# A change to a kernel

A Trainium2 kernel in raw Bass. Each change is traced through the code before it is run; then its result is given, and at the end why.

## The inputs

From the reference program:

~~~python
kernel_name = 'mk_macaron_d1_jaxref_r8_64c3c9'
_drawn_inputs = setup_inputs
def setup_inputs(seed: int=0):
    np.random.seed(seed)
    _w = jnp.asarray
    def _L0_attn_setup():
        import jax, jax.numpy as jnp
        import numpy as np
        import math
        DIM = 128
        HEADS = 16
        DIM_K = DIM // HEADS
        SEQ = 256
        def _rope_tables(seq_len, dim):
            pos = jnp.arange(seq_len, dtype=jnp.float32)[:, None]
            freqs = jnp.exp(jnp.arange(0, dim, 2, dtype=jnp.float32) * (-math.log(10000.0) / dim))
            ang = pos * freqs
            return (jnp.cos(ang), jnp.sin(ang))
        def _apply_rope(x, cos, sin):
            even = x[..., ::2]
            odd = x[..., 1::2]
            return jnp.concatenate([even * cos - odd * sin, even * sin + odd * cos], axis=-1)
        key = jax.random.key(seed)
        ks = jax.random.split(key, 6)
        B, S, D = (2, SEQ, DIM)
        scale = 1.0 / math.sqrt(D)
        return {'x': jax.random.normal(ks[0], (B, S, D), dtype=jnp.float32), 'wq': jax.random.normal(ks[1], (D, D), dtype=jnp.float32) * scale, 'wk': jax.random.normal(ks[2], (D, D), dtype=jnp.float32) * scale, 'wv': jax.random.normal(ks[3], (D, D), dtype=jnp.float32) * scale, 'wo_w': jax.random.normal(ks[4], (D, D), dtype=jnp.float32) * scale, 'wo_b': jax.random.normal(ks[5], (D,), dtype=jnp.float32) * 0.01}
    _L0_attn_in = _L0_attn_setup()
    def _L0_ffn_setup():
        import jax, jax.numpy as jnp
        import numpy as np
        E = 16
        K = 4
        B, S, H, I = (4, 128, 128, 256)
        key = jax.random.key(seed)
        k0, k1, k2, k3 = jax.random.split(key, 4)
        scale = 0.02
        return {'hidden_states': jax.random.normal(k0, (B, S, H), jnp.float32), 'router_w': jax.random.normal(k1, (H, E), jnp.float32) * scale, 'router_b': jnp.zeros((E,), jnp.float32), 'w1': jax.random.normal(k2, (E, H, I), jnp.float32) * scale, 'b1': jnp.zeros((E, I), jnp.float32), 'w2': jax.random.normal(k3, (E, I, H), jnp.float32) * scale, 'b2': jnp.zeros((E, H), jnp.float32)}
    _L0_ffn_in = _L0_ffn_setup()
    _d = {'L0_attn_x': _L0_attn_in['x'], 'L0_attn_wq': _L0_attn_in['wq'], 'L0_attn_wk': _L0_attn_in['wk'], 'L0_attn_wv': _L0_attn_in['wv'], 'L0_attn_wo_w': _L0_attn_in['wo_w'], 'L0_attn_wo_b': _L0_attn_in['wo_b'], 'L0_ffn_router_w': _L0_ffn_in['router_w'], 'L0_ffn_router_b': _L0_ffn_in['router_b'], 'L0_ffn_w1': _L0_ffn_in['w1'], 'L0_ffn_b1': _L0_ffn_in['b1'], 'L0_ffn_w2': _L0_ffn_in['w2'], 'L0_ffn_b2': _L0_ffn_in['b2']}
    _x0 = _d['L0_attn_x']
    _d['L0_attn_x'] = jax.random.normal(jax.random.fold_in(jax.random.key(seed), 1), (1, 2048, 128), dtype=_x0.dtype)
    del _x0
    return _d
def setup_inputs(seed=0):
    import zlib
    import numpy as np
    out = dict(_drawn_inputs(seed))
    spreads = {'L0_ffn_router_b': (0.0, 0.1), 'L0_ffn_b1': (0.0, 0.8), 'L0_ffn_b2': (0.0, 0.1)}
    factors = {'L0_attn_wo_b': 4.698, 'L0_ffn_w1': 2.998, 'L0_ffn_w2': 2.694}
    for name, (base, spread) in spreads.items():
        noise = np.random.default_rng([zlib.crc32(name.encode()), seed]).standard_normal(out[name].shape)
        drawn = base * np.exp(spread * noise) if base else spread * noise
        out[name] = jnp.asarray(drawn.astype(out[name].dtype))
    for name, factor in factors.items():
        out[name] = (out[name] * factor).astype(out[name].dtype)
    return out
~~~

## The kernel

This version passes the check below. Parts that the changes do not touch are left out, as marked.

~~~python
from contextlib import ExitStack
import concourse.bass as bass
from concourse import mybir
F32 = mybir.dt.float32
F32R = mybir.dt.float32r
ALU = mybir.AluOpType
ACT = mybir.ActivationFunctionType
AX_X = mybir.AxisListType.X
P = 128
SEQ = 2048
DIM = 128
NT = SEQ // P
BLK = 512
NB = SEQ // BLK
TPB = BLK // P
E = 16
TOPK = 4
INNER = 256
HALVES = INNER // P
UNITS = E * HALVES
TURN = 10
HEADS = 16
DK = DIM // HEADS
HG = 4
NG = HEADS // HG
QUAD = 32
ROW_M = 3 * DK
VW = DK + 1
EPS = 1e-5
SCALE = DK ** -0.5
def f32(ap):
    return ap.bitcast(F32)
# ... lines 33 to 60 left out
def inverse_deviation(nc, dve, chain, mv, var, small, sem_var, sem_sqrt):
# ... lines 62 to 64 left out
    chain.link(nc.vector.tensor_tensor(small[:, 2, :], small[:, 1, :], small[:, 1, :], ALU.mult))
    chain.link(nc.vector.tensor_tensor(small[:, 3, :], small[:, 2, :], var[:], ALU.mult))
    chain.link(nc.vector.tensor_scalar(small[:, 2, :], small[:, 3, :], -0.5, 1.5, ALU.mult, ALU.add))
    chain.link(nc.vector.tensor_tensor(small[:, 4, :], small[:, 2, :], small[:, 1, :], ALU.mult))
def normalize_block(nc, x_tok, mv, small, h_tok, b, sem_h):
    for t in range(b * TPB, (b + 1) * TPB):
        last = nc.vector.tensor_scalar(h_tok[:, t, :], x_tok[:, t, :], mv[:, t, 0:1], small[:, 4, t:t + 1],
                                       ALU.subtract, ALU.mult)
    last.then_inc(sem_h, 1)
def transpose_block(nc, bank, tok, b, ident, sem):
    for t in range(TPB):
        last = nc.tensor.transpose(bank[:, t * P:(t + 1) * P], tok[:, b * TPB + t, :], ident[:])
    last.then_inc(sem, 1)
def ffn_phase(nc, nm, dram, consts, x_tok, st, mv, weights, first, ahead=None):
    w1h, w1l, w2h, w2l, b2h, b2l, rw2 = weights
    ident, identr, onehot, b1, rb = (consts[n] for n in ("ident", "identr", "onehot", "b1", "rb"))
    with ExitStack() as ctx:
        def sb(name, shape, dt=F32):
            return ctx.enter_context(nc.sbuf_tensor(nm + name, shape, dt))
        def pb(name, shape):
            return ctx.enter_context(nc.psum_tensor(nm + name + "_ps", shape, F32))
        def sem(name):
            return ctx.enter_context(nc.semaphore(nm + name))
# ... lines 88 to 90 left out
        lg, ex, gt, eq, cs = (sb(n, [P, NT, E]) for n in ("lg", "ex", "gt", "eq", "cs"))
        first_e = sb("first_e", [P, NT, E])
        top8 = sb("top8", [P, NT, 8])
        tot, rtot = sb("tot", [P, NT]), sb("rtot", [P, NT])
        ct = sb("ct", [P, NT, E])
        c2 = sb("c2", [P, NT, P], F32R)
        c2T = sb("c2T", [P, SEQ], F32R)
# ... lines 98 to 100 left out
        h_tok = gc[:].rearrange("p a (t d) -> p (a t) d", d=DIM)
        yl = sb("y_or_logits", [P, SEQ])
        mv_b = sb("mv_b", [P, TPB, 2])
        warm = sb("warm", [P, 1])
        lT = yl[0:2 * E, :]
        yT = yl[:, 0:BLK]
# ... lines 107 to 113 stand in the diff
            w1f, w2f = sb("w1f", [P, E * INNER]), sb("w2f", [P, E * INNER])
            b2f, rwf = sb("b2f", [P, DIM]), sb("rwf", [P, E])
            s_x = [sem(f"x{b}") for b in range(NB)]
            s_small = sem("small_in")
            s_w = [[sem(f"w{m + 1}_{c}") for c in range(NCH)] for m in range(2)]
# ... lines 119 to 125 stand in the diff
        s_dve, s_act = sem("dve_chain"), sem("act_chain")
        s_var, s_sqrt, s_h = sem("var"), sem("sqrt"), sem("h_tok")
        s_tp, s_hh, s_hl = sem("h_transposed"), sem("hh"), sem("hl")
        s_lg, s_lm, s_ex, s_c2 = sem("logits"), sem("logits_less_max"), sem("exp"), sem("c2")
        s_ctp, s_c2T = sem("c2_transposed"), sem("c2T")
        s_mid, s_gelu, s_cb, s_gc = sem("mid"), sem("gelu"), sem("cb"), sem("gc")
        s_ghi, s_glo, s_down, s_acc = sem("gh"), sem("gl"), sem("down"), sem("acc_copied")
        s_yt, s_xn = sem("y_transposed"), sem("x_new")
        s_lt, s_ltc, s_init = sem("logits_T"), sem("logits_T_copied"), sem("init")
        s_stats, s_aggr, s_mv = sem("stats"), sem("aggregated"), sem("mean_var")
        SLOTS = 4
        block = ctx.enter_context(nc.Block())
        @block.sync
        def _(sp):
            if first:
                xv = dram["x"].rearrange("(t p) d -> p t d", p=P)
                for b in range(NB):
                    sp.dma_start(x_tok[:, b * TPB:(b + 1) * TPB, :], xv[:, b * TPB:(b + 1) * TPB, :]).then_inc(s_x[b], 16)
                epc = CH // INNER
                for c in range(NCH):
                    sp.dma_start(w1f[:, c * CH:(c + 1) * CH].rearrange("p (e i) -> p e i", i=INNER),
                                 dram["w1"][c * epc:(c + 1) * epc].rearrange("e p i -> p e i")).then_inc(s_w[0][c], 16)
                    sp.dma_start(w2f[:, c * CH:(c + 1) * CH].rearrange("p (e t h) -> p e t h", t=HALVES, h=DIM),
                                 dram["w2"][c * epc:(c + 1) * epc].rearrange("e (t p) h -> p e t h", p=P)).then_inc(s_w[1][c], 16)
                for dst, src in ((wqk[:], "wqk"), (wv[:], "wv"), (sel_in, "sel")):
                    sp.wait_ge(s_wlo, 2 * NCH)
                    sp.dma_start(dst, dram[src]).then_inc(s_ahead, 16)
                sp.wait_ge(s_ahead, 16 * 3)
            else:
                ov = dram["out"].rearrange("(t p) d -> p t d", p=P)
                for b in range(NB):
                    sp.wait_ge(s_xn, b + 1)
                    sp.dma_start(ov[:, b * TPB:(b + 1) * TPB, :], x_tok[:, b * TPB:(b + 1) * TPB, :]).then_inc(s_out, 16)
# ... lines 159 to 171 stand in the diff
                        if c == NCH - 1:
                            pool.wait_ge(s_w[m][c], 16)
                            nc.gpsimd.tensor_copy(hi[:, s], src[:, s]).then_inc(s_hi_last, 1)
                            pool.wait_ge(s_hi_last, m + 1)
                        else:
                            pool.wait_ge(s_hi, 2 + 2 * c + m + 1)
                        nc.gpsimd.tensor_tensor(dst[:, s], src[:, s], f32(hi[:, s]), ALU.subtract).then_inc(s_wlo, 1)
                pool.wait_ge(s_ahead, 16 * 3)
                nc.gpsimd.tensor_copy(sel[:], sel_in).then_inc(s_tables, 1)
        @block.scalar
        def _(act):
            if first:
                for dst, src in ((ident[:], "ident"), (b1[:], "b1"), (rb[:], "rb"), (b2f[:], "b2"), (rwf[:], "rw")):
                    act.dma_start(dst, dram[src]).then_inc(s_small, 16)
                act.dma_start(onehot_in, dram["onehot"]).then_inc(s_onehot, 16)
                act.wait_ge(s_small, 16 * 5)
                act.wait_ge(s_rw, 1)
                for dst, src in ((rw2[:, 0:E], rwf[:]), (b2h[:], b2f[:])):
                    nc.scalar.copy(dst, src).then_inc(s_hi, 1)
            act.wait_ge(s_var, 1)
            nc.scalar.activation(small[:, 0, :], var[:], ACT.Sqrt).then_inc(s_sqrt, 1)
            if first:
                def split_high(c):
                    for m, (dst, src) in enumerate(((w1h, w1f), (w2h, w2f))):
# ... lines 196 to 213 stand in the diff
            nc.scalar.activation(ex[:], lg[:], ACT.Exp).then_inc(s_ex, 1)
            if first:
                split_high(2)
            act.sem_inc(s_gelu, SLOTS)
            act.sem_inc(s_acc, 1)
            def gelu(b, u):
# ... lines 220 to 240 stand in the diff
            copy_acc(NB - 1)
        @block.vector
        def _(dve):
            ch = Chain(dve, s_dve)
            if first:
# ... lines 246 to 249 left out
            if first:
                dve.wait_ge(s_hi, 2)
                nc.vector.tensor_tensor(rw2[:, E:2 * E], rwf[:], f32(rw2[:, 0:E]), ALU.subtract).then_inc(s_small_lo, 1)
                nc.vector.tensor_tensor(b2l[:], b2f[:], f32(b2h[:]), ALU.subtract).then_inc(s_small_lo, 1)
            inverse_deviation(nc, dve, ch, mv, var, small, s_var, s_sqrt)
            normalize_block(nc, x_tok, mv, small, h_tok, 0, s_h)
            for b in range(NB):
                if b + 1 < NB:
                    normalize_block(nc, x_tok, mv, small, h_tok, b + 1, s_h)
# ... lines 259 to 261 left out
            dve.wait_ge(s_init, 2)
            ch.link(nc.vector.memset(first_e[:, :, 0:1], 0.0))
            dve.wait_ge(s_lg, 1)
            ch.link(nc.vector.tensor_reduce(lg[:], acc[:].rearrange("p (t s e) -> p t e s", s=2, e=E), AX_X, ALU.add))
# ... lines 266 to 268 left out
            thr = top8[:, :, TOPK - 1:TOPK].to_broadcast([P, NT, E])
            nc.vector.tensor_tensor(gt[:], lg[:], thr, ALU.is_gt)
            ch.link(nc.vector.tensor_tensor(eq[:], lg[:], thr, ALU.is_equal))
            nc.vector.tensor_tensor(lg[:], lg[:], top8[:, :, 0:1].to_broadcast([P, NT, E]),
                                    ALU.subtract).then_inc(s_lm, 1)
            flat = "p t e -> p (t e)"
            nc.vector.tensor_tensor_scan(cs[:].rearrange(flat), first_e[:].rearrange(flat), eq[:].rearrange(flat), 0.0,
                                         ALU.mult, ALU.add)
            ch.link(nc.vector.tensor_reduce(tot[:], gt[:], AX_X, ALU.add))
            ch.link(nc.vector.scalar_tensor_tensor(out=ct[:], in0=cs[:], scalar=-float(TOPK),
                                                   in1=tot[:].unsqueeze(2).to_broadcast([P, NT, E]),
                                                   op0=ALU.add, op1=ALU.add))
            ch.link(nc.vector.scalar_tensor_tensor(out=eq[:], in0=ct[:], scalar=0.0, in1=eq[:], op0=ALU.is_le, op1=ALU.mult))
            ch.link(nc.vector.tensor_tensor(gt[:], gt[:], eq[:], ALU.add))
            dve.wait_ge(s_ex, 1)
            ch.link(nc.vector.tensor_tensor(ex[:], ex[:], gt[:], ALU.mult))
            ch.link(nc.vector.tensor_reduce(tot[:], ex[:], AX_X, ALU.add))
            ch.link(nc.vector.reciprocal(rtot[:], tot[:]))
            ch.link(nc.vector.scalar_tensor_tensor(out=ct[:], in0=ex[:], scalar=0.5,
                                                   in1=rtot[:].unsqueeze(2).to_broadcast([P, NT, E]),
                                                   op0=ALU.mult, op1=ALU.mult))
            ch.link(nc.vector.tensor_copy(c2[:, :, 0:E], ct[:]))
            nc.vector.tensor_tensor(c2[:, :, E:2 * E], ct[:], f32(c2[:])[:, :, 0:E], ALU.subtract).then_inc(s_c2, 1)
            dve.sem_inc(s_glo, SLOTS)
            def gate(b, u):
                U = b * UNITS + u
                dve.wait_ge(s_gelu, U + 1 + SLOTS)
                dve.wait_ge(s_cb, b * E + u // HALVES + 1)
                dve.wait_ge(s_glo, U + 1)
                nc.vector.tensor_tensor(gc[:, u % 4, :], g[:, u % 2, :], cb[:, u // HALVES % 2, :],
                                        ALU.mult).then_inc(s_gc, 1)
# ... lines 300 to 336 left out
        def _(pe):
            if first:
                pe.wait_ge(s_small, 16 * 5)
            def transpose_h(b):
                pe.wait_ge(s_h, b + 1)
                transpose_block(nc, mid[:, b, :], h_tok, b, ident, s_tp)
            def logits(b):
                pe.wait_ge(s_hl, b + 1)
                if b >= 2:
                    pe.wait_ge(s_ltc, b - 1)
                s = slice(b * BLK, (b + 1) * BLK)
                nc.tensor.matmul(cb[:, b % 2, :], rw2[:], hh[:, s], start=True, stop=False)
                nc.tensor.matmul(cb[:, b % 2, :], rw2[:], hl[:, s], start=False, stop=True).then_inc(s_lt, 1)
            def logits_to_tokens(b):
                pe.wait_ge(s_ltc, b + 1)
                for t in range(b * TPB, (b + 1) * TPB):
                    last = nc.tensor.transpose(acc[:, t * 2 * E:(t + 1) * 2 * E], lT[:, t * P:(t + 1) * P],
                                               ident[0:2 * E, 0:2 * E])
# ... lines 355 to 358 left out
            if first:
# ... lines 360 to 367 left out
            def mids(b, u):
                e, half = u % UNITS // HALVES, u % HALVES
                U = b * UNITS + u
                if not (isinstance(U, int) and U < 4):
                    pe.wait_ge(s_gelu, U + 1)
                w = slice(e * INNER + half * P, e * INNER + (half + 1) * P)
                if first and u < UNITS and w.start % CH == 0:
                    pe.wait_ge(s_wlo, 2 * (w.start // CH) + 1)
                ts = bass.ts(b + u // UNITS, BLK)
# ... lines 377 to 379 left out
            def spread(b, e):
                G = b * E + e
                if not (isinstance(G, int) and G < 2):
                    pe.wait_ge(s_gc, 2 * G - 2)
                nc.tensor.matmul(cb[:, e % 2, :], onehot[:, e % E * P:(e % E + 1) * P], c2T[:, bass.ts(b + e // E, BLK)],
# ... lines 385 to 388 left out
            if first:
                pe.wait_ge(s_tables, 2)
            for b in range(NB):
                for t in range(TPB):
                    mm = nc.tensor.matmul(c2_banks[b][:, t * P:(t + 1) * P], c2[:, b * TPB + t, :], identr[:],
                                          start=True, stop=True)
                mm.then_inc(s_ctp, 1)
                if b in (1, 2):
                    pe.wait_ge(s_c2T, b)
                    spread(0, b - 1)
# ... lines 399 to 405 stand in the diff
                if not (last and u + LEAD >= UNITS):
                    mids(b, u + LEAD)
                    if (u + LEAD) % HALVES == 0:
# ... lines 409 to 414 stand in the diff
                pe.wait_ge(s_glo, b * UNITS + u + 1 + SLOTS)
                w = slice((e * HALVES + half) * DIM, (e * HALVES + half + 1) * DIM)
                if first and w.start % CH == 0:
                    pe.wait_ge(s_wlo, 2 * (w.start // CH) + 2)
                for n, (wp, gp) in enumerate(((w2h, gh), (w2h, gl), (w2l, gh))):
# ... lines 420 to 427 stand in the diff
                    mm = nc.tensor.transpose(aux[:, t * P:(t + 1) * P], yT[:, t * P:(t + 1) * P], ident[:])
                mm.then_inc(s_yt, 1)
            blocks_loop(pe, step)
            transpose_y(NB - 1)
def load_queries(sp, qm, s_qm, q_scratch, b, g):
    for h in range(HG):
        rows = slice(QUAD * h, QUAD * (h + 1))
        src = q_scratch[b, g, rows] if isinstance(b, int) else q_scratch[bass.ds(b, 1), g, rows].squeeze(0)
        sp.dma_start(f32(qm[g][rows, h, :]), src).then_inc(s_qm[g], 16)
def project_phase(nc, dram, consts, x_tok, mv, kr, hT, wqk, sel, qm, s_qm, q_scratch):
    nm = "pr_"
    ident = consts["ident"]
    with ExitStack() as ctx:
        def sb(name, shape, dt=F32):
            return ctx.enter_context(nc.sbuf_tensor(nm + name, shape, dt))
        def sem(name):
            return ctx.enter_context(nc.semaphore(nm + name))
        work = sb("work", [P, 4, BLK])
# ... lines 446 to 452 stand in the diff
        qs = sb("qs", [P, 4, BLK], F32R)
        pj = ctx.enter_context(nc.psum_tensor(nm + "pj", [P, 4, BLK], F32))
        rp = ctx.enter_context(nc.psum_tensor(nm + "rp", [P, 4, BLK], F32))
        s_ones, s_zero, s_dve = sem("ones_loaded"), sem("zeros"), sem("dve_chain")
        s_rope = [sem(f"rope{b}") for b in range(NB)]
        s_var, s_sqrt, s_h, s_tp, s_hT = sem("var"), sem("sqrt"), sem("h"), sem("tp"), sem("hT")
        s_pj, s_pjr, s_rot, s_rh, s_rl = sem("pj"), sem("pj_read"), sem("rot"), sem("rh"), sem("rl")
        s_rp, s_ev = sem("replicated"), sem("replicated_read")
        s_qst = [sem(f"q_stored{g}") for g in range(NG)]
        block = ctx.enter_context(nc.Block())
        @block.sync
# ... lines 464 to 480 stand in the diff
                        sp.wait_ge(s_zero, g + 1)
                        load_queries(sp, qm, s_qm, q_scratch, 0, g)
            for gi in range(NG):
                sp.wait_ge(s_qst[gi], 16 * NB)
        @block.gpsimd
        def _(pool):
            for g in range(NG):
                nc.gpsimd.memset(f32(qm[g][:]), 0.0).then_inc(s_zero, 1)
        @block.scalar
        def _(act):
            act.wait_ge(s_var, 1)
            nc.scalar.activation(small[:, 0, :], var[:], ACT.Sqrt).then_inc(s_sqrt, 1)
# ... lines 493 to 499 stand in the diff
                    act.wait_ge(s_rp, (J - 1) * NG)
                nc.scalar.copy(rh[:, J % 2, :], rr[:, J % 2, :]).then_inc(s_rh, 1)
            high(0)
            for b in range(NB):
                for j in range(2):
                    J = 2 * b + j
                    if J + 1 < 2 * NB:
                        high(J + 1)
                    for gi in range(NG):
                        act.wait_ge(s_rp, J * NG + gi + 1)
                        if j == 0:
                            if b:
                                act.wait_ge(s_qst[gi], 16 * b)
                            nc.scalar.copy(qs[:, gi, :], rp[:, gi, :]).then_inc(s_ev, 1)
                        else:
                            nc.scalar.activation(kr[:, gi, b * BLK:(b + 1) * BLK], rp[:, gi, :], ACT.Identity,
                                                 bias=ones[:, 0:1]).then_inc(s_ev, 1)
        @block.vector
        def _(dve):
            ch = Chain(dve, s_dve)
            inverse_deviation(nc, dve, ch, mv, var, small, s_var, s_sqrt)
            for b in range(NB):
                normalize_block(nc, x_tok, mv, small, h_tok, b, s_h)
            def rotate(J):
# ... lines 524 to 531 stand in the diff
                nc.vector.tensor_tensor(rr[:, j, :], ra[:, j, :], rbm[:, j, :], ALU.add).then_inc(s_rot, 1)
            rotate(0)
            for J in range(2 * NB):
                if J + 1 < 2 * NB:
                    rotate(J + 1)
                dve.wait_ge(s_rh, J + 1)
                if J >= 2:
                    dve.wait_ge(s_rp, (J - 1) * NG)
# ... lines 540 to 559 stand in the diff
                    project(J + 2)
                pe.wait_ge(s_rl, J + 1)
                for gi in range(NG):
                    if J:
                        pe.wait_ge(s_ev, (J - 1) * NG + gi + 1)
                    w = slice(gi * P, (gi + 1) * P)
                    nc.tensor.matmul(rp[:, gi, :], sel[:, 2 * j, w], rh[:, j, :], start=True, stop=False)
                    mm = nc.tensor.matmul(rp[:, gi, :], sel[:, 2 * j + 1, w], rl[:, j, :], start=False, stop=True)
                    mm.then_inc(s_rp, 1)
def attention_phase(nc, dram, consts, x_tok, st, mv, kr, hT, wv, qm, s_qm, q_scratch):
    nm = "at_"
    ident, identr = consts["ident"], consts["identr"]
# ... lines 572 to 576 left out
    NGR = NB * NG
# ... lines 578 to 581 left out
    WINDOW[3].insert(0, ("acc", -1, 0))
# ... lines 583 to 585 left out
    O_BANK, X_BANK = (FLAT.index(("acc", -1, 0)) + 1) % RING, (FLAT.index(("acc", -1, 0)) + 2) % RING
    def place(item):
        return FLAT.index(item)
    with ExitStack() as ctx:
        def sb(name, shape, dt=F32):
            return ctx.enter_context(nc.sbuf_tensor(nm + name, shape, dt))
        def sem(name):
            return ctx.enter_context(nc.semaphore(nm + name))
        def pb(name, shape):
            return ctx.enter_context(nc.psum_tensor(nm + name + "_ps", shape, F32))
        v = sb("v", [P, NT, HEADS, VW])
# ... lines 597 to 599 left out
        mfull = sb("mfull", [P, TPB, P], F32R)
# ... lines 601 to 603 left out
        o_all = hT[:].rearrange("p (t d) -> p t d", d=DIM)
# ... lines 605 to 609 left out
        acc = pb("acc", [P, BLK])
        s_vp, s_ve, s_dve, s_fin = sem("v_done"), sem("v_copied"), sem("dve_chain"), sem("last_blocks")
        s_in, s_init = sem("in"), sem("init")
# ... lines 613 to 618 left out
        block = ctx.enter_context(nc.Block())
        def wait(eng, s, value):
            if not (isinstance(value, int) and value <= 0):
                eng.wait_ge(s, value)
        def groups(eng, group):
            group(0, 0, 0)
            with eng.Fori(0, NB - 1) as it:
                for k in range(1, NG + 1):
                    group(it * NG + k, k, it)
            for k in range(1, NG):
                group((NB - 1) * NG + k, k, NB - 1)
        def exists(G):
            return not isinstance(G, int) or G < NGR
        @block.sync
        def _(sp):
            for dst, src in ((wo[:], "wo"), (wob[:], "wob")):
                sp.dma_start(dst, dram[src]).then_inc(s_in, 16)
            def store_max_rows(k):
                for h in range(HG):
                    rows = slice(QUAD * h + ROW_M, QUAD * h + ROW_M + 2)
                    sp.dma_start(f32(qm[k % NG][rows, h, :]), f32(mrows[rows, :])).then_inc(s_mrow, 16)
            sp.wait_ge(s_mr, 1)
            store_max_rows(0)
            def group(G, k, it):
                if exists(G + 3):
                    wait(sp, s_st, G * 2 * STEPS)
                    load_queries(sp, qm, s_qm, q_scratch, it + (k + 3) // NG, (k + 3) % NG)
                if exists(G + 1):
# ... lines 647 to 652 stand in the diff
                wait(act, s_mt, G + 1)
                wait(act, s_mrow, G * 64)
                nc.scalar.copy(mrows[:], ring[:, bank, :]).then_inc(s_mr, 1)
            def copy_acc(G):
                wait(act, s_pv, G * STEPS + STEPS)
                nc.scalar.copy(acc_s[:], acc[:]).then_inc(s_accs, 1)
            for b in range(NB):
                act.wait_ge(s_vp, b + 1)
                nc.scalar.copy(v[:, b * TPB:(b + 1) * TPB, :, 0:DK].rearrange("p t h d -> p (t h) d"),
                               st_ps[:, b // 2, b % 2 * BLK:(b % 2 + 1) * BLK].rearrange("p (n d) -> p n d", d=DK)).then_inc(s_ve, 1)
            copy_max_rows(0, (PROLOGUE.index(("rows", 0, 0)) - len(PROLOGUE)) % RING)
            def group(G, k, it):
                for s in range(STEPS):
                    T = G * STEPS + s
                    if s == 1 and k:
                        copy_acc(G - 1)
                    for pair in range(2):
                        if s == 14 and pair == 0 and exists(G + 1):
                            copy_max_rows(G + 1, place(("rows", 1, 0)) % RING)
                        act.wait_ge(s_st, T * 2 + pair + 1)
                        wait(act, s_pv, T - 1)
                        nc.scalar.activation(probs[:, 2 * (s % 2) + pair, :], st_ps[:, pair, :], ACT.Exp,
                                             scale=SCALE).then_inc(s_exp, 1)
            groups(act, group)
            nc.scalar.activation(warm[:], ident[:, 0:1], ACT.Sqrt)
            copy_acc(NGR - 1)
# ... lines 679 to 686 stand in the diff
                    wait(dve, s_mm, G * 3 - 3)
                dve.wait_ge(s_mx, V + 1)
                nc.vector.tensor_reduce(mpart[:, k % 2, u // CHUNKS, u % CHUNKS:u % CHUNKS + 1], ring[:, bank, :], AX_X, ALU.max).then_inc(s_red, 1)
            def negate_max(G, k):
# ... lines 691 to 694 left out
                mf = mfull[:].rearrange("p t (h r) -> p t h r", r=QUAD)
                mq = mx[:].rearrange("p (h t) -> p t h", t=TPB)
                if isinstance(G, int) and G == 0:
                    dve.wait_ge(s_init, 3)
                nc.vector.tensor_scalar(mf[:, :, :, ROW_M], mq, -1.0, None, ALU.mult).then_inc(s_mm, 1)
                dve.wait_ge(s_mm, G * 3 + 2)
                nc.vector.scalar_tensor_tensor(out=mf[:, :, :, ROW_M + 1], in0=mq, scalar=-1.0,
                                               in1=f32(mfull[:]).rearrange("p t (h r) -> p t h r", r=QUAD)[:, :, :, ROW_M],
                                               op0=ALU.mult, op1=ALU.subtract).then_inc(s_mm, 1)
            def normalize(G, k, it):
                b, g = it + k // NG, k % NG
                dve.wait_ge(s_at, G + 1)
                m4 = ring[:, place(("acc", -1, 0)) % RING, :].rearrange("p (t h r) -> p t h r", t=TPB, r=QUAD)
                nc.vector.reciprocal(rden[:], m4[:, :, :, DK]).then_inc(s_rd, 1)
                dve.wait_ge(s_rd, G + 1)
                tiles = slice(b * TPB, (b + 1) * TPB) if isinstance(b, int) else bass.ds(b * TPB, TPB)
                out = o_all[:, tiles, g * HG * DK:(g + 1) * HG * DK].rearrange("p t (h d) -> p t h d", d=DK)
                nc.vector.tensor_tensor(out, m4[:, :, :, 0:DK], rden[:].unsqueeze(3).to_broadcast([P, TPB, HG, DK]),
                                        ALU.mult).then_inc(s_o, 1)
# ... lines 714 to 745 left out
        def _(pe):
# ... lines 747 to 764 left out
            def max_scores(G, k, it, u, bank):
                V, g = G * MU + u, k % NG
                h, t, c = u // (TPB * CHUNKS), u // CHUNKS % TPB, u % CHUNKS
                if u == 0:
                    pe.wait_ge(s_qm[g], 64 * (it + k // NG + 1))
# ... lines 770 to 813 left out
            pe.wait_ge(s_init, 3)
# ... lines 815 to 847 left out
            def transpose_o(b):
                pe.wait_ge(s_o, (b + 1) * NG)
                if b == 0:
                    pe.wait_ge(s_in, 32)
                transpose_block(nc, ring[:, O_BANK, :], o_all, b, ident, s_ot)
# ... lines 853 to 859 left out
            values(NGR - 1, NG - 1, STEPS - 1)
            bank_free(NGR, place(("acc", -1, 0)))
            transpose_acc(NGR - 1, place(("acc", -1, 0)) % RING)
            transpose_o(NB - 1)
            project_out(NB - 1)
def macaron_kernel(nc, dram):
    with ExitStack() as ctx:
        def sb(name, shape, dt=F32):
            return ctx.enter_context(nc.sbuf_tensor(name, shape, dt))
        x_tok = sb("x_tok", [P, NT, DIM])
        w1h, w1l = sb("w1h", [P, E * INNER], F32R), sb("w1l", [P, E * INNER], F32R)
        w2h, w2l = sb("w2h", [P, E * INNER], F32R), sb("w2l", [P, E * INNER], F32R)
        b2h, b2l = sb("b2h", [P, DIM], F32R), sb("b2l", [P, DIM], F32R)
        rw2 = sb("rw2", [P, P], F32R)
        consts = {
            "ident": sb("ident", [P, P]), "identr": sb("identr", [P, P], F32R),
            "onehot": sb("onehot", [P, E * P], F32R), "b1": sb("b1", [P, E * HALVES]), "rb": sb("rb", [2 * E, 1]),
# ... lines 877 to 880 left out
        sel = sb("sel", [P, 4, NG * P], F32R)
        q_scratch = nc.dram_tensor("q_scratch", [NB, NG, P, BLK], F32, kind="Internal").ap()
        ffn_phase(nc, "f1_", dram, consts, x_tok, st, mv, weights, first=True, ahead=(wqk, wv, sel))
        with ExitStack() as kv:
            kr = kv.enter_context(nc.sbuf_tensor("kr", [P, NG, SEQ], F32R))
            hT = kv.enter_context(nc.sbuf_tensor("hT", [P, SEQ], F32))
            qm = [kv.enter_context(nc.sbuf_tensor(f"qm{g}", [P, HG, BLK], F32R)) for g in range(NG)]
            s_qm = [kv.enter_context(nc.semaphore(f"queries_loaded{g}")) for g in range(NG)]
            project_phase(nc, dram, consts, x_tok, mv, kr, hT, wqk, sel, qm, s_qm, q_scratch)
            attention_phase(nc, dram, consts, x_tok, st, mv, kr, hT, wv, qm, s_qm, q_scratch)
        ffn_phase(nc, "f2_", dram, consts, x_tok, st, mv, weights, first=False)
def shape_constants(np):
    even, odd = np.arange(0, DIM, 2), np.arange(1, DIM, 2)
    pos = np.arange(SEQ, dtype=np.float32)
    freqs = np.exp(np.arange(0, DIM, 2, dtype=np.float32) * np.float32(-np.log(10000.0) / DIM)).astype(np.float32)
# ... lines 896 to 902 stand in the diff
    rows = (((0, 2)), (1,), (0, 1), (2,))
    for f, thirds in enumerate(rows):
        for third in thirds:
            for g in range(NG):
                for h in range(HG):
                    for d in range(DK):
# ... lines 909 to 915 stand in the diff
           L0_ffn_router_b, L0_ffn_w1, L0_ffn_b1, L0_ffn_w2, L0_ffn_b2):
    import numpy as np
    import concourse.bacc as bacc
    from concourse.bass_utils import run_bass_kernel_spmd
    c = shape_constants(np)
    pa, pb = c.pop("perm_a"), c.pop("perm_b")
    wq, wk = np.asarray(L0_attn_wq), np.asarray(L0_attn_wk)
    arrays = {
        "x": np.asarray(L0_attn_x).reshape(SEQ, DIM),
        "wqk": np.concatenate([wq[pa].T, wq[pb].T, wk[pa].T, wk[pb].T], axis=1),
        "wv": np.asarray(L0_attn_wv).T, "wo": np.asarray(L0_attn_wo_w).T,
        "wob": np.broadcast_to(np.asarray(L0_attn_wo_b), (P, DIM)),
        "rw": np.asarray(L0_ffn_router_w), "rb": np.concatenate([np.asarray(L0_ffn_router_b), np.zeros(E, np.float32)]).reshape(2 * E, 1),
        "w1": np.asarray(L0_ffn_w1), "w2": np.asarray(L0_ffn_w2),
        "b1": np.asarray(L0_ffn_b1).reshape(E, HALVES, P).transpose(2, 0, 1).reshape(P, E * HALVES),
        "b2": np.concatenate([np.asarray(L0_ffn_b2)] * 2 + [np.zeros((P - 2 * E, DIM), np.float32)], axis=0),
        **c,
    }
    arrays = {n: np.ascontiguousarray(a) for n, a in arrays.items()}
    nc = bacc.Bacc("TRN2", target_bir_lowering=False, num_devices=1)
    dram = {n: nc.dram_tensor("in_" + n, a.shape, F32, kind="ExternalInput").ap() for n, a in arrays.items()}
    dram["out"] = nc.dram_tensor("out", (SEQ, DIM), F32, kind="ExternalOutput").ap()
    macaron_kernel(nc, dram)
    r = run_bass_kernel_spmd(nc, [{"in_" + n: a for n, a in arrays.items()}], core_ids=[0])
    return r.results[0]["out"].reshape(1, SEQ, DIM)
~~~

## The check

Each version is built for the chip and then run in the instruction-level simulator with its race detector on. The run must end, and the outputs must be finite and agree with the reference within bounds. A version can fail by a data race, a semaphore race, a deadlock, NaN or inf, wrong values, a read of memory that it has not written, or a refusal by the build. The simulator fills memory that was never written with NaN and refuses most reads of bytes that still belong to an earlier tile.

## Change 1, to the kernel above

~~~diff
--- before.py
+++ after.py
@@ -107,7 +107,7 @@
         mid = pb("mid", [P, 4, BLK])
         cb = pb("cb", [P, 2, BLK])
         acc, aux = pb("acc", [P, BLK]), pb("aux", [P, BLK])
-        c2_banks = (cb[:, 0, :], cb[:, 1, :], aux[:], acc[:])
+        c2_banks = (cb[:, 0, :], cb[:, 1, :], acc[:], aux[:])
         CH = 1024
         NCH = E * INNER // CH
         if first:
@@ -119,7 +119,7 @@
             s_hi, s_small_lo = sem("weights_hi"), sem("small_lo")
             s_wlo, s_rw, s_ahead = sem("weights_lo"), sem("router_zeros"), sem("loaded_ahead")
             wqk, wv, sel = ahead
-            onehot_in = yl[:]
+            onehot_in = yl[0:2 * E, :]
             sel_in = w1f[:, 0:4 * NG * P].rearrange("p (f c) -> p f c", f=4)
             s_tables, s_onehot, s_hi_last = sem("tables"), sem("onehot_loaded"), sem("weights_hi_last_chunk")
         s_out = sem("out")
@@ -159,13 +159,15 @@
                 sp.wait_ge(s_out, 16 * NB)
         @block.gpsimd
         def _(pool):
+            if first:
+                nc.gpsimd.memset(f32(onehot[:]), 0.0).then_inc(s_onehot, 1)
+                pool.wait_ge(s_small, 16 * 5)
+                pool.wait_ge(s_onehot, 16 + 1)
+                nc.gpsimd.tensor_copy(onehot[0:2 * E, :], onehot_in).then_inc(s_tables, 1)
+                nc.gpsimd.tensor_copy(identr[:], ident[:]).then_inc(s_tables, 1)
             nc.gpsimd.memset(f32(c2[:]), 0.0).then_inc(s_init, 1)
             nc.gpsimd.memset(first_e[:], 1.0).then_inc(s_init, 1)
             if first:
-                pool.wait_ge(s_small, 16 * 5)
-                pool.wait_ge(s_onehot, 16)
-                nc.gpsimd.tensor_copy(onehot[:], onehot_in).then_inc(s_tables, 1)
-                nc.gpsimd.tensor_copy(identr[:], ident[:]).then_inc(s_tables, 1)
                 for c in range(NCH):
                     for m, (dst, src, hi) in enumerate(((w1l, w1f, w1h), (w2l, w2f, w2h))):
                         s = slice(c * CH, (c + 1) * CH)
@@ -196,18 +198,18 @@
                         act.wait_ge(s_w[m][c], 16)
                         nc.scalar.copy(dst[:, c * CH:(c + 1) * CH], src[:, c * CH:(c + 1) * CH]).then_inc(s_hi, 1)
                 split_high(0)
-                act.wait_ge(s_tables, 1)
+            def copy_logits(b):
+                if first and b == 0:
+                    act.wait_ge(s_tables, 1)
+                act.wait_ge(s_lt, b + 1)
+                nc.scalar.activation(lT[:, b * BLK:(b + 1) * BLK], cb[0:2 * E, b % 2, :],
+                                     ACT.Identity, bias=rb[0:2 * E, 0:1]).then_inc(s_ltc, 1)
             for b in range(NB):
                 act.wait_ge(s_tp, b + 1)
                 nc.scalar.copy(hh[:, b * BLK:(b + 1) * BLK], mid[:, b, :]).then_inc(s_hh, 1)
                 if b:
-                    copy_logits = b - 1
-                    act.wait_ge(s_lt, copy_logits + 1)
-                    nc.scalar.activation(lT[:, copy_logits * BLK:(copy_logits + 1) * BLK], cb[0:2 * E, copy_logits % 2, :],
-                                         ACT.Identity, bias=rb[0:2 * E, 0:1]).then_inc(s_ltc, 1)
-            act.wait_ge(s_lt, NB)
-            nc.scalar.activation(lT[:, (NB - 1) * BLK:], cb[0:2 * E, (NB - 1) % 2, :],
-                                 ACT.Identity, bias=rb[0:2 * E, 0:1]).then_inc(s_ltc, 1)
+                    copy_logits(b - 1)
+            copy_logits(NB - 1)
             if first:
                 split_high(1)
             act.wait_ge(s_lm, 1)
@@ -220,21 +222,27 @@
                 act.wait_ge(s_mid, b * UNITS + u + 1)
                 nc.scalar.activation(g[:, u % 2, :], mid[:, u % 4, :], ACT.Gelu,
                                      bias=b1[:, u % UNITS:u % UNITS + 1]).then_inc(s_gelu, 1)
+            def copy_c2T(b):
+                act.wait_ge(s_ctp, b + 1)
+                nc.scalar.copy(c2T[:, b * BLK:(b + 1) * BLK], c2_banks[b]).then_inc(s_c2T, 1)
             def step(b, u):
-                if not (isinstance(b, int) and (b, u) == (NB - 1, UNITS - 1)):
+                if not (isinstance(b, int) and (b, u) in ((0, 0), (NB - 1, UNITS - 1))):
                     gelu(b, u + 1)
                 act.wait_ge(s_gc, b * UNITS + u + 1)
                 act.wait_ge(s_down, b * UNITS + u + 1)
                 nc.scalar.copy(gh[:, u % 4, :], gc[:, u % 4, :]).then_inc(s_ghi, 1)
-                if u == 1 and not (isinstance(b, int) and b == 0):
+                if isinstance(b, int) and b == 0:
+                    if u + 2 < NB:
+                        copy_c2T(u + 2)
+                elif u == 1:
                     copy_acc(b - 1)
             def copy_acc(b):
                 act.wait_ge(s_down, SLOTS + (b + 1) * UNITS)
                 nc.scalar.copy(yT, acc[:]).then_inc(s_acc, 1)
             gelu(0, 0)
-            for b in range(NB):
-                act.wait_ge(s_ctp, b + 1)
-                nc.scalar.copy(c2T[:, b * BLK:(b + 1) * BLK], c2_banks[b]).then_inc(s_c2T, 1)
+            gelu(0, 1)
+            copy_c2T(0)
+            copy_c2T(1)
             blocks_loop(act, step)
             if first:
                 nc.scalar.activation(warm[:], ident[:, 0:1], ACT.Sqrt)
@@ -399,7 +407,6 @@
             if first:
                 pe.wait_ge(s_small_lo, 2)
             pe.sem_inc(s_down, SLOTS)
-            pe.wait_ge(s_c2T, NB)
             LEAD = 3
             def step(b, u):
                 last = isinstance(b, int) and b == NB - 1
@@ -409,6 +416,8 @@
                         spread(b, (u + LEAD) // HALVES)
                 e, half = u // HALVES, u % HALVES
                 if u == 0:
+                    if isinstance(b, int) and b == 0:
+                        pe.wait_ge(s_c2T, NB - 1)
                     pe.wait_ge(s_acc, b + 1)
                     for n, b2 in enumerate((b2h, b2l)):
                         nc.tensor.matmul(acc[:], b2[:], c2T[:, bass.ts(b, BLK)], start=(n == 0), stop=False)
@@ -420,8 +429,11 @@
                     mm = nc.tensor.matmul(acc[:], wp[:, w], gp[:, u % 4, :], start=False,
                                           stop=(u == UNITS - 1 and n == 2))
                 mm.then_inc(s_down, 1)
-                if u == 3 and not (isinstance(b, int) and b == 0):
-                    transpose_y(b - 1)
+                if u == 3:
+                    if isinstance(b, int) and b == 0:
+                        pe.wait_ge(s_c2T, NB)
+                    else:
+                        transpose_y(b - 1)
             def transpose_y(b):
                 pe.wait_ge(s_acc, b + 2)
                 for t in range(TPB):
@@ -446,7 +458,8 @@
         h_tok = work[:].rearrange("p a (t d) -> p (a t) d", d=DIM)
         ra, rbm = work[:, 0:2, :], work[:, 2:4, :]
         var, small = sb("var", [P, NT]), sb("small", [P, 5, NT])
-        rope = sb("rope", [P, 2, 2, BLK])
+        RB = 3
+        rope = sb("rope", [P, RB, 2, BLK])
         ones = sb("ones_rows", [P, 1])
         rr = sb("rot", [P, 2, BLK])
         rh, rl = sb("rot_hi", [P, 2, BLK], F32R), sb("rot_lo", [P, 2, BLK], F32R)
@@ -464,17 +477,17 @@
         def _(sp):
             sp.dma_start(ones[:], dram["ones_rows"]).then_inc(s_ones, 16)
             def load_rope(b):
-                if b >= 2:
-                    sp.wait_ge(s_pjr, 2 * (b - 1))
-                sp.dma_start(rope[:, b % 2], dram["rope"][:, :, b * BLK:(b + 1) * BLK]).then_inc(s_rope[b], 16)
-            load_rope(0)
-            load_rope(1)
+                if b >= RB:
+                    sp.wait_ge(s_pjr, 2 * (b - RB + 1))
+                sp.dma_start(rope[:, b % RB], dram["rope"][:, :, b * BLK:(b + 1) * BLK]).then_inc(s_rope[b], 16)
+            for b in range(RB):
+                load_rope(b)
             for b in range(NB):
                 for gi in range(NG):
                     sp.wait_ge(s_ev, (2 * b) * NG + gi + 1)
                     sp.dma_start(q_scratch[b, gi], f32(qs[:, gi, :])).then_inc(s_qst[gi], 16)
-                if b + 2 < NB:
-                    load_rope(b + 2)
+                if b + RB < NB:
+                    load_rope(b + RB)
                 if b == 0:
                     for g in range(3):
                         sp.wait_ge(s_qst[g], 16)
@@ -493,7 +506,7 @@
             act.wait_ge(s_ones, 16)
             for b in range(NB):
                 act.wait_ge(s_tp, b + 1)
-                nc.scalar.copy(hT[:, b * BLK:(b + 1) * BLK], pj[:, b, :]).then_inc(s_hT, 1)
+                nc.scalar.copy(hT[:, b * BLK:(b + 1) * BLK], rp[:, b, :]).then_inc(s_hT, 1)
             def high(J):
                 act.wait_ge(s_rot, J + 1)
                 if J >= 2:
@@ -524,8 +537,8 @@
                 b, j = J // 2, J % 2
                 dve.wait_ge(s_rope[b], 16)
                 dve.wait_ge(s_pj, J + 1)
-                nc.vector.tensor_tensor(ra[:, j, :], pj[:, 2 * j, :], rope[:, b % 2, 0, :], ALU.mult)
-                nc.vector.tensor_tensor(rbm[:, j, :], pj[:, 2 * j + 1, :], rope[:, b % 2, 1, :], ALU.mult).then_inc(s_pjr, 1)
+                nc.vector.tensor_tensor(ra[:, j, :], pj[:, 2 * j, :], rope[:, b % RB, 0, :], ALU.mult)
+                nc.vector.tensor_tensor(rbm[:, j, :], pj[:, 2 * j + 1, :], rope[:, b % RB, 1, :], ALU.mult).then_inc(s_pjr, 1)
                 dve.wait_ge(s_pjr, J + 1)
                 if J >= 2:
                     dve.wait_ge(s_rl, J - 1)
@@ -540,20 +553,21 @@
                 nc.vector.tensor_tensor(rl[:, J % 2, :], rr[:, J % 2, :], f32(rh[:, J % 2, :]), ALU.subtract).then_inc(s_rl, 1)
         @block.tensor
         def _(pe):
-            for b in range(NB):
-                pe.wait_ge(s_h, b + 1)
-                transpose_block(nc, pj[:, b, :], h_tok, b, ident, s_tp)
             def project(J):
                 b, j = J // 2, J % 2
-                pe.wait_ge(s_hT, NB if j else max(b + 1, 2))
+                pe.wait_ge(s_hT, b + 1)
                 if J >= 2:
                     pe.wait_ge(s_pjr, J - 1)
                 for m in range(2):
                     w = slice((2 * j + m) * DIM, (2 * j + m + 1) * DIM)
                     mm = nc.tensor.matmul(pj[:, 2 * j + m, :], wqk[:, w], hT[:, b * BLK:(b + 1) * BLK], start=True, stop=True)
                 mm.then_inc(s_pj, 1)
-            project(0)
-            project(1)
+            for b in range(NB):
+                pe.wait_ge(s_h, b + 1)
+                transpose_block(nc, rp[:, b, :], h_tok, b, ident, s_tp)
+                if b in (1, 2):
+                    project(b - 1)
+            pe.wait_ge(s_hT, NB)
             for J in range(2 * NB):
                 j = J % 2
                 if J + 2 < 2 * NB:
@@ -647,6 +661,10 @@
                     sp.wait_ge(s_mr, G + 2)
                     store_max_rows(k + 1)
             groups(sp, group)
+        @block.gpsimd
+        def _(pool):
+            nc.gpsimd.memset(f32(mfull[:]), 0.0).then_inc(s_init, 1)
+            nc.gpsimd.memset(v[:, :, :, DK:VW], 1.0).then_inc(s_init, 1)
         @block.scalar
         def _(act):
             def copy_max_rows(G, bank):
@@ -679,8 +697,6 @@
         @block.vector
         def _(dve):
             nc.vector.memset(acc[:], 0.0).then_inc(s_init, 1)
-            nc.vector.memset(f32(mfull[:]), 0.0).then_inc(s_init, 1)
-            nc.vector.memset(v[:, :, :, DK:VW], 1.0).then_inc(s_init, 1)
             def reduce_max(G, k, u, bank):
                 V = G * MU + u
                 if u == 0:
@@ -896,7 +912,7 @@
     ang = (freqs[:, None] * pos[None, :]).astype(np.float32)
     cos, sin = np.cos(ang), np.sin(ang)
     rope = np.stack([np.concatenate([cos, cos]), np.concatenate([-sin, sin])], axis=1).astype(np.float32)
-    onehot = np.zeros((P, E, P), np.float32)
+    onehot = np.zeros((2 * E, E, P), np.float32)
     for e in range(E):
         onehot[e, e] = onehot[E + e, e] = 1.0
     sel = np.zeros((P, 4, NG, HG, QUAD), np.float32)
@@ -909,7 +925,7 @@
                         sel[(g * HG + h) * DK + d, f, g, h, third * DK + d] = 1.0
     ones_rows = np.zeros((HG, QUAD), np.float32)
     ones_rows[:, ROW_M:ROW_M + 2] = 1.0
-    return {"rope": rope, "onehot": onehot.reshape(P, E * P), "sel": sel.reshape(P, 4, NG * P),
+    return {"rope": rope, "onehot": onehot.reshape(2 * E, E * P), "sel": sel.reshape(P, 4, NG * P),
             "ones_rows": ones_rows.reshape(P, 1), "ident": np.eye(P, dtype=np.float32),
             "perm_a": np.concatenate([even, odd]), "perm_b": np.concatenate([odd, even])}
 def kernel(L0_attn_x, L0_attn_wq, L0_attn_wk, L0_attn_wv, L0_attn_wo_w, L0_attn_wo_b, L0_ffn_router_w,
~~~

### Trace

1. Hunks in order.
- `c2_banks`: blocks 2 and 3 swap, now `acc` then `aux`.
- `onehot_in`: now `yl[0:2 * E, :]`, 32 rows.
- FFN Pool: `onehot` memset (`s_onehot` +1), then both table copies, placed before the `c2`/`first_e` memsets.
- FFN Activation: `copy_logits` becomes a function; its `s_tables` wait moves.
- FFN Activation: `gelu(0, 1)` and `copy_c2T(0)`, `(1)` precede the loop; copies 2 and 3 move into block 0 steps.
- FFN PE: the `s_c2T` wait for NB is split into NB-1 at u=0 and NB at u=3.
- Project: `rope` has three slots; `load_rope` follows.
- Project: h transposes go to `rp`, not `pj`; Activation copies from `rp`; the first two `project` calls are interleaved with the transposes.
- Attention: two memsets move from Vector to Pool, both on `s_init`.
- Host: `onehot` shrinks to 32 rows.

2. Table loading. The DMA fills `yl[0:32, 0:2048]` from a [32, 2048] array, so shapes agree. Can `s_onehot` reach 17 early? The DMA supplies 16 and the memset 1; 17 is the whole total, so `pool.wait_ge(s_onehot, 16 + 1)` needs both. The copy into `onehot[0:2 * E, :]` therefore follows the memset that zeroes all 128 rows, and rows 32 to 127 hold zero. `s_small` still reaches 80 by five DMAs, and Pool's wait depends on nothing Pool does later. Closed.

3. `lT` overlaps `onehot_in`. Activation's first write of `lT` is in `copy_logits(0)`, which waits `s_tables` 1, raised by the `onehot` copy that reads the staging rows. The `hh` copies moved ahead of that wait do not touch `yl`. The calls run b=0,1,2 inside the loop and 3 after it. Closed.

4. FFN c2T order. Activation runs `gelu(0,0)`, `gelu(0,1)`, `copy_c2T(0)`, `copy_c2T(1)`. PE at b=1 needs `s_c2T` 1 and at b=2 needs 2, both available; b=3 writes `aux` without a wait. PE then raises `s_down` by 4. Activation step(0,0) waits `s_gc` 1, which gate(0,0) gives after spread(0,0); it then copies block 2 out of `acc`. Step(0,1) copies block 3 out of `aux`.
The initial `mids` calls are in omitted lines, so whether `s_mid` 2 precedes PE's first `s_c2T` wait cannot be read directly. LEAD=3 is consistent with three mids issued ahead of the loop.

5. Is `acc` overwritten before copy 2 has read it? PE's bias matmul at (0,0) waits `s_c2T` 3, and the third increment is that copy. `aux` is next written by `transpose_y(0)` in block 1, after PE has waited for 4 at u=3 of block 0. Spread(0,2) and those after it in block 0's early steps use c2T block 0. The g slots hold: gelu(0,2) reuses slot 0 after step(0,0) has waited `s_gc` 1. Closed.

6. Space in the project phase, in bytes. Persistent: x_tok 8192, four weights 65536, b2h/b2l 1024, rw2 512, ident and identr 1024, onehot 8192, b1 128, rb about 32, sel 8192; the omitted declarations, by their uses, wqk 2048, wv 512, st and mv about 512. That is 95904. kr 32768, hT 8192 and qm 32768 bring 169632. Project adds work 8192, var and small 384, rope 12288, ones about 32, rr 4096, rh and rl 8192, qs 8192, reaching 211008. The Trainium skill's SBUF page gives about 208 KiB usable, 212992. It fits by about 1984 bytes, subject to the omitted declarations.

7. Rope slots. `load_rope(3)` reuses slot 0 and waits `s_pjr` 2*(3-3+1)=2, after J=0 and J=1 have read block 0. Rotate uses `b % RB`. Loads 0, 1, 2 take distinct slots. Closed.

8. Transposes in `rp`. PE writes banks `rp[:, 0..3]`; Activation copies each to hT and raises `s_hT`. `pe.wait_ge(s_hT, NB)` stands before the first replication matmul into `rp`, so no transpose result is lost. `project(0)` follows transpose 1 and waits `s_hT` 1; `project(1)` follows transpose 2, also with `s_hT` 1. Both read only hT block 0. `pj` now belongs to project alone. PSUM closes.

9. The source of these transposes is `h_tok`, a view of `work`, whose plane a holds tiles 4a to 4a+3, i.e. block a. The same storage is also `ra, rbm = work[:, 0:2, :], work[:, 2:4, :]`. What keeps Vector's rotate from overwriting h before PE reads it?
Vector normalizes blocks 0 to 3, then calls `rotate(0)`. That waits `s_rope[0]` 16 and `dve.wait_ge(s_pj, J + 1)`, which is `s_pj` 1. It writes `ra[:, 0, :]` (plane 0) and `rbm[:, 0, :]` (plane 2).
PE now runs transpose 0, transpose 1, project(0), transpose 2, project(1), transpose 3. `s_pj` 1 comes from project(0)'s last matmul, before PE has issued transpose 2, which reads `h_tok` tiles 8 to 11, exactly plane 2.

10. Could another wait order them? PE's `pe.wait_ge(s_h, 3)` says Vector has written block 2; it gives Vector nothing back. `s_rope[0]` is a DMA from DRAM and says nothing about PE. Rotate's lines from 524 to 531 are printed in the hunk and hold no `s_tp` or `s_hT` wait. In rotate(0) the `s_pjr` wait comes after both writes, and J>=2 guards the `s_rl` wait.
Before the change project(0) followed all four transposes. Per the Trainium skill's TensorE page, matmuls complete in program order, so `s_pj` 1 then implied that every h read was done. That edge is gone.

11. J=1 repeats it. rotate(1) waits `s_pj` 2, from project(1), issued before transpose 3. It writes `rbm[:, 1, :]`, plane 3, which is block 3, read by transpose 3. J=0's plane 0 and J=1's plane 1 are safe, since transposes 0 and 1 precede project(0). Two planes thus have an unordered PE read and Vector write of SBUF.

12. Attention memsets. `mfull` and the last column of `v` are written by Pool in SBUF, which is legal. `s_init` still totals 3 and both printed waits ask for 3, so no subset meets them. Activation fills only columns 0:DK of `v`, disjoint from the memset. Closed.

13. The project-phase overlap is missing an ordering edge on every schedule, whichever access happens to win in time. It precedes any attention-phase concern, and the printed FFN steps produced no fault. A wrong value may follow if Vector wins, but the detector meets the unordered accesses to `work` first. Forecast: a data race on planes 2 and 3 of `work`, between rotate's `rbm` write and the later h transposes.

Verdict before the run: it fails with a data race (chance of passing: 4 in 100).

### Result

The version failed with a data race.

~~~text
RaceCondition: Single-core race (core 0)
WRITE(pr_work) without proper synchronization with prior op READ(pr_work) which is PE instruction #923, but this WRITE is only synchronized with PE instructions through #922.
Prior Instruction I-2553 :  PE Matmult wait:S[pr_h]>=3 out=[dt.float32@pr_rp_set+1024:[[2048, 128], [1, 128]]] in=[dt.float32@ident_set:[[128, 128], [1, 128]], dt.float32@pr_work_set+1024:[[2048, 128], [1, 128]]] start_tensor_calc=True stop_tensor_calc=True is_transpose=True tile_size=(128, 128) tile_position=(0, 0) 
Current Instruction I-2464 : DVE TensorTensor out=[dt.float32@pr_work_set+1024:[[2048, 128], [1, 512]]] in=[dt.float32@pr_pj_set+512:[[2048, 128], [1, 512]], dt.float32@pr_rope_set+512:[[3072, 128], [1, 512]]] op=AluOpType.mult  update:S[pr_pj_read]++1
~~~

## Trying a fix

Steps 9 to 11 found it: PE #923, behind `S[pr_h]>=3`, reads `pr_work` at +1024, plane 2, which the DVE `rbm` write also covers; Vector is synchronized only through #922. Vector needs `s_tp` 3 for J=0 and 4 for J=1; waiting there keeps the early projections.

~~~diff
--- before.py
+++ after.py
@@ -537,4 +537,6 @@
                 b, j = J // 2, J % 2
                 dve.wait_ge(s_rope[b], 16)
+                if J < 2:
+                    dve.wait_ge(s_tp, J + 3)
                 dve.wait_ge(s_pj, J + 1)
                 nc.vector.tensor_tensor(ra[:, j, :], pj[:, 2 * j, :], rope[:, b % RB, 0, :], ALU.mult)
~~~

`s_tp` 3 and 4 come from the last transposes of blocks 2 and 3, so planes 2 and 3 are read before `rbm` overwrites them. No cycle appears: Vector raises all four `s_h` counts before `rotate(0)`, and neither projection waits for rotate. The increments come in PE order, so the uncounted fourth is safe. No memory is added. The remaining risk is a later fault in attention or the second FFN that this race hid. Chance of passing: 91 in 100.

The patched version passed the check.

The pass confirms that the race is gone and that no later fault was hidden in the simulator; the patched version was not run on a chip. It says nothing of any hunk alone. The patch cures the fault and keeps the early projections. It orders a little more than the fault needs: the `ra` writes to planes 0 and 1 now wait too, though only `rbm` needs it. The wait could stand between the two `tensor_tensor` lines; that form was not run.

## Why change 1 failed

Rule: a write by one engine that must follow another engine's read of the same bytes has to be ordered after that read, here by a wait, direct or through other engines, on a count raised when the read is done or later. The message shows that this order was missing. Before the change `project(0)` came after all four transposes. Matmuls complete in program order, as step 10 says, so `s_pj` 1 covered every read of `work` by a transpose. The Trainium skill's overview page calls unsynchronised concurrent access to the same memory a real hazard; a chip could transpose rotary products in place of h, but the version was not run on one.

The trace in hindsight. Steps 9 and 10 decided it, and both hold.

The sum in step 6 recounts: 169632 + 41376 = 211008 bytes, under the page's about 208 KiB.

Step 4 rested on the left-out first `mids` calls and step 6 on left-out declarations. The patched version's pass settles both for the build and the simulator only.

The second pair, in step 11, plane 3 between `rotate(1)` and transpose 3, is not named by the message. The patched version does not have it, since `rotate(1)` waits for `s_tp` 4, which comes only with transpose 3.

To carry over. When instructions that raise a semaphore are moved ahead of others on their engine, as the projections were moved ahead of transposes on PE, check each wait on that semaphore for reads and writes it used to cover by program order, above all where the waiting engine reuses the same buffer under another name.
